# A change to a kernel

A Trainium2 kernel in raw Bass. Each change is traced through the code before it is run; then its result is given, and at the end why.

## The inputs

From the reference program:

~~~python
kernel_name = 'mk_cond_resid_d2_seqx_r8_5d1e61'
~~~

The reference program's inputs, by name, type and shape:

~~~text
x: float32 [32, 32, 512]
itok_Bx16_0_63: int32 [32, 16]
itok_B_207_1644: int32 [32]
itok_B_0_7: int32 [32]
L0_cond_Wq: float32 [4096, 512]
L0_cond_Wk: float32 [1024, 512]
L0_cond_Wv: float32 [1024, 512]
L0_cond_Wo: float32 [512, 4096]
L0_cond_q_norm_w: float32 [128]
L0_cond_k_norm_w: float32 [128]
L0_cond_k_cache: float32 [64, 32, 8, 128]
L0_cond_v_cache: float32 [64, 32, 8, 128]
L1_cond_W: float32 [512, 512]
L1_cond_Wr: float32 [8, 512]
L1_cond_A: float32 [8, 16, 512]
L1_cond_B: float32 [8, 512, 16]
~~~

## The kernel

This version passes the check below. Parts that the changes do not touch are left out, as marked.

~~~python
from contextlib import ExitStack
import concourse.bass as bass
from concourse import mybir
ALU = mybir.AluOpType
ACT = mybir.ActivationFunctionType
AX = mybir.AxisListType
F32 = mybir.dt.float32
# ... lines 8 to 13 stand in the diff
PAGES, PSIZE, NPP = 64, 32, 16
L = NPP * PSIZE
REP = HQ // HK
GK = 2
GROUPS = HK // GK
TILES = BATCH * SEQ // P
ROWS = P // SEQ
PAIRS = ROWS * GK
KC = HID // P
LC = L // P
PPC = P // PSIZE
KEYS = L + SEQ
HALVES = 10
# ... lines 27 to 32 stand in the diff
SCALE = 1.0 / float(D) ** 0.5
EPS = 1e-6
BIG = 1e30
# ... lines 36 to 40 left out
def walk(eng, body):
# ... lines 42 to 46 left out
        body(g, TILES - 1, final)
    with eng.Fori(0, GROUPS - 1) as g:
        group(g, False)
# ... lines 50 to 55 stand in the diff
        sb = lambda n, s, d=F32: ctx.enter_context(nc.sbuf_tensor(n, s, d))
        pb = lambda n, s: ctx.enter_context(nc.psum_tensor(n, s, F32))
        sem = lambda n: ctx.enter_context(nc.semaphore(n))
        w_hi = sb("w_hi", [P, NBLK, KC, 512], F32R)
        w_lo = sb("w_lo", [P, NBLK, KC, 512], F32R)
        wo_hi = sb("wo_hi", [P, GQ, HID], F32R)
        wo_lo = sb("wo_lo", [P, GQ, HID], F32R)
        stage = sb("stage", [P, 2, 2, 512])
# ... lines 64 to 68 left out
        rope_v = sb("rope_v", [P, 512])
# ... lines 70 to 77 left out
        qT_hi = sb("qT_hi", [P, GK, ROWS, REP, SEQ], F32R)
        qT_lo = sb("qT_lo", [P, GK, ROWS, REP, SEQ], F32R)
        kT = sb("kT", [P, ROWS, NPP + 1, 2, GK, SEQ], F32R)
# ... lines 81 to 89 stand in the diff
        oT_hi = sb("oT_hi", [P, GQ, P], F32R)
        oT_lo = sb("oT_lo", [P, GQ, P], F32R)
        mask = sb("mask", [P, ROWS, KEYS], BF16)
        y_tile = sb("y_tile", [P, HID])
# ... lines 94 to 97 left out
        norm_w = sb("norm_w", [P, 2, D])
        warm = sb("warm", [P, 1])
        minus_half = sb("minus_half", [P, REP])
        row_i = sb("row_i", [BATCH, 1], I32)
        row_f = sb("row_f", [BATCH, 1])
        pos = sb("pos", [P, TILES])
        in_page = sb("in_page", [P, 1])
        in_row = sb("in_row", [P, 1])
        lang_t = sb("lang_t", [P, TILES])
        v_base = sb("v_base", [P, BATCH * LC])
        step_idx = sb("step_idx", [P, ROWS * LC], I32)
        pages = sb("pages", [1, BATCH * NPP], I32)
        expert = sb("expert", [P, E_])
        mask_w = sb("mask_w", [P, 2, D])
        SX = pb("SX", [P, 1536])
        PT = pb("PT", [P, 1024])
# ... lines 114 to 124 stand in the diff
                 "l1_base l1_sum l1_out trig_w step_idx_ready base_ready warm").split()
# ... lines 126 to 131 stand in the diff
        lang_i = y_tile.bitcast(I32)[:, 384:384 + BATCH]
        CREDIT = 1
        MIN_CREDIT = 2
# ... lines 135 to 149 left out
        def three_pass(out_ps, lhs, rhs, n, first=0, stop_at=None):
# ... lines 151 to 157 left out
        wide = [bank(0), bank(1), bank(2), PT[:, 0:512], PT[:, 512:1024], O[:, :]]
# ... lines 159 to 161 left out
        SX_AT = (512 - 9 * SEQ, 1024 - 8 * SEQ)
# ... lines 163 to 168 left out
        def unit_views(ps, dst):
            src = ps.rearrange("p (h q s) -> p h q s", h=GK, q=UNIT_PAGES)
            return src, [dst[:, :, z, :, :].rearrange("p q h s -> p h q s") for z in range(2)]
        first_units = kT[:, :, :, :, :, :].rearrange("p b j z h s -> p (b j) z h s")
        def unit_split(u, startup):
            return first_units[:, u * UNIT_PAGES:(u + 1) * UNIT_PAGES] if startup else k_split[:, :, :, :, :]
# ... lines 175 to 179 left out
        def half_parts(m):
            if m < WO_FIRST:
                c = 2 * (m % 2)
                return tuple(w[:, m // 2, c:c + 2, :] for w in (w_hi, w_lo))
            c = 2 * (m - WO_FIRST)
            return tuple(w[:, c:c + 2, :] for w in (wo_hi, wo_lo))
# ... lines 186 to 191 left out
        def l1_stage(m):
            if m < 2:
                return stage[:, m, :, :]
            flat = stage[:, m % 2, :, :].rearrange("p c n -> p (c n)")
# ... lines 196 to 201 stand in the diff
            if not isinstance(t, int):
                return t + 1 if p == 1 else None
            if t == 0:
                return {2: 0, 3: 1}.get(p)
            return t + 1 if t < TILES - 1 and p == 1 else None
        def next_tile(g, t):
            return (g + 1, 0) if isinstance(t, int) and t == TILES - 1 else (g, t + 1)
        block = ctx.enter_context(nc.Block())
        @block.sync
        def _(sp):
            for s in credits:
# ... lines 213 to 219 stand in the diff
                c = m % 2
                sp.dma_start(stage[:, c, :, :], src.rearrange("a p n -> p (a n)").rearrange("p (c n) -> p c n", c=KC)
                             [:, 2 * c:2 * c + 2, :]).then_inc(sm["stage1_in" if c else "stage0_in"], 16)
            def next_half(g, m):
                sp.wait_ge(sm["w_lo_ready"], g * HALVES + m - 1)
                sp.nop(nofuse=True)
                load_half(g, m)
            def load_x(i, tn):
                sp.wait_ge(sm["x_ready"], i)
# ... lines 229 to 243 stand in the diff
                rows = mask_dram[bass.ds(t * ROWS + 2 * half, 2), :].rearrange("(a b) n -> a (b n)", a=1)
                sp.dma_start(mask[:, 2 * half:2 * half + 2, :].rearrange("p b n -> p (b n)"),
                             rows.to_broadcast([P, 2 * KEYS])).then_inc(sm["mask1_in" if half else "mask0_in"], 16)
            def load_kn(n, g, u):
                sp.wait_ge(sm["ku_done"], n)
                sp.nop(nofuse=True)
                sp.dma_start(kn[:, :, :], kv[bass.ds(g * TOKENS_CACHED + u * (2 * P), 2 * P), 0:GK * D]
                             .rearrange("(c p) n -> p c n", p=P)).then_inc(sm["kn_in"], 16)
            def store_unit(n, g, u, startup):
                sp.wait_ge(sm["ku_ready"], n + 1)
                sp.nop(nofuse=True)
                src = unit_split(u, startup)
                sp.dma_start(kT_dram[bass.ds(g * PAGES + u * UNIT_PAGES, UNIT_PAGES), :, :].rearrange("q d n -> d q n"),
                             src.rearrange("p q z h s -> p q (z h s)").bitcast(F32)).then_inc(sm["ku_stored"], 16)
# ... lines 258 to 295 stand in the diff
                last = final and fixed and t == TILES - 1
                gn, tn = next_tile(g, t)
                n_unit = UNITS + g * UNITS
# ... lines 299 to 303 left out
                if final and fixed and t == TILES - 2:
                    for m in range(2):
                        sp.wait_ge(sm["w_lo_ready"], GROUPS * HALVES + m - 1)
                        sp.dma_start(stage[:, m, :, :], w1T.rearrange("p (c n) -> p c n", c=KC)[:, 2 * m:2 * m + 2, :]
                                     ).then_inc(sm["stage1_in" if m else "stage0_in"], 16)
                sp.wait_ge(sm["y_stored"], (i + 1) * 16)
                sp.nop(nofuse=True)
                sp.dma_start(y_tile[:, :], y_rows[bass.ds(t, 1), :, :].rearrange("a p n -> p (a n)")
                             ).then_inc(sm["y_in"], 16)
# ... lines 313 to 319 stand in the diff
                    next_half(g, WO_FIRST + 2)
                    if not final:
                        load_kn(n_unit + 1, g + 1, 1)
# ... lines 323 to 329 stand in the diff
                        store_unit(n_unit, g + 1, 0, False)
                        load_kn(n_unit + 2, g + 1, 2)
                        store_unit(n_unit + 1, g + 1, 1, False)
# ... lines 333 to 343 left out
                if final and fixed and t == TILES - 2:
                    sp.wait_ge(sm["w_lo_ready"], GROUPS * HALVES + 1)
                    sp.dma_start(l1_stage(2), aT.rearrange("p (c n) -> p c n", c=KC)).then_inc(sm["stage0_in"], 16)
# ... lines 347 to 357 stand in the diff
                if last:
                    for b in range(ROWS):
                        n = 1 if b == ROWS - 1 else 2
                        sp.wait_ge(sm["pv_done"], CREDIT + i * PAIRS + b * GK + GK)
# ... lines 362 to 364 left out
                sp.wait_ge(sm["y_added"], CREDIT + i + 1)
# ... lines 366 to 375 left out
        def _(pe):
            xs = lambda c: (x_hi[:, c, :], x_lo[:, c, :])
            def proj(i, k, part, wcount):
                first, n = part
                if first == 0:
                    if k == 0:
                        pe.wait_ge(sm["x_ready"], i + 1)
                    pe.wait_ge(sm["raw_ready"], i * NBLK + k)
                    pe.wait_ge(sm["w_lo_ready"], wcount + 2 * k + 2)
                mm = three_pass(PROJ[:, :], xs, lambda c: (w_hi[:, k, c, :], w_lo[:, k, c, :]), n, first, KC - 1)
                if first + n == KC:
                    mm.then_inc(sm["proj_done"], 1)
            def turn_unit(ps, src):
                for h in range(GK):
                    for c in range(2):
                        at = (h * 2 + c) * P
# ... lines 392 to 406 left out
            def score(i, p):
# ... lines 408 to 416 left out
                for k, (j0, j1) in enumerate(parts_of_score(p)):
                    pe.wait_ge(sm["min_ready"], n + 1 + k)
                    k_hi, k_lo = (kT[:, b, j0:j1, z, h, :] for z in range(2))
                    at = SX_AT[p % 2] + j0 * SEQ
# ... lines 421 to 444 left out
            def project_out(i, h, wcount):
                if h == 0:
                    pe.wait_ge(sm["y_added"], CREDIT + i)
                pe.wait_ge(sm["w_lo_ready"], wcount + 2 * h)
                pe.wait_ge(sm["o_ready"], CREDIT + i * PAIRS + PAIRS - GK + h + 1)
                mm = three_pass(MISC[:, :], lambda c: (oT_hi[:, c, :], oT_lo[:, c, :]),
                                lambda c: (wo_hi[:, c, :], wo_lo[:, c, :]), REP, h * REP, GQ - 1)
# ... lines 452 to 463 stand in the diff
            pe.wait_ge(sm["kT_new_ready"], 1)
            turn_q(0, 0)
            pe.wait_ge(sm["raw_ready"], NBLK)
            turn_q(0, 1)
            pe.wait_ge(sm["ku_ready"], UNITS)
            score(0, 0)
            score(0, 1)
            def body(g, t, final):
                i = g * TILES + t
                fixed = isinstance(t, int)
                end_of_group = fixed and t == TILES - 1
                last = final and end_of_group
# ... lines 476 to 564 left out
            for t in range(TILES):
                if t + 4 < TILES:
                    dense(t + 4)
                up(t)
                if t + 2 < TILES:
# ... lines 570 to 587 stand in the diff
                act.wait_ge(sm["trig"], 2 * n + 2)
                nc.scalar.activation(cos[:, ts, :], cos[:, ts, :], ACT.Sin).then_inc(sm["const_ready"], 1)
            def take_block(i, k):
# ... lines 591 to 612 left out
            def take_qT(i, h):
                act.wait_ge(sm["q_turned"], i * GK + h + 1)
                src = PROJ if h else MISC
# ... lines 616 to 631 left out
            def round_half(n, m, hi, src):
                act.wait_ge(sm["stage1_in" if m % 2 else "stage0_in"], (n // 2 + m // 2 + 1) * 16)
                nc.scalar.activation(hi, src, ACT.Copy).then_inc(sm["w_hi_ready"], 1)
            def round_weights(g, t, p, final):
                for m in range(HALVES):
# ... lines 637 to 643 left out
                        act.wait_ge(sm["proj_done"], (g + 1) * TILES * NBLK - NBLK + m // 2 + 1)
                    round_half(group * HALVES, m, half_parts(m)[0], stage[:, m % 2, :, :])
                for m in range(4):
# ... lines 647 to 683 stand in the diff
                        square_block(i + 1, 2)
                        take_kT_new(i + 1)
                    if p + 2 < PAIRS:
                        exponent(i, p + 2)
                    elif p == PAIRS - 2 and not last:
                        exponent(i + 1, 0)
# ... lines 690 to 695 stand in the diff
                    if not last and p == 2:
                        take_block(i + 1, 1)
# ... lines 698 to 725 left out
        def _(dve):
            V = nc.vector
            count = [0]
            def setup(ins):
                count[0] += 1
                ins.then_inc(sm["setup"], 1)
                dve.wait_ge(sm["setup"], count[0])
            def rest_half(n, m, lo, hi, src):
                dve.wait_ge(sm["w_hi_ready"], n + m + 1)
                dve.wait_ge(sm["w_lo_ready"], n + m)
                V.tensor_tensor(lo, src, hi.bitcast(F32), ALU.subtract).then_inc(sm["w_lo_ready"], 1)
            def rest_weights(g, t, p, final):
                for m in range(HALVES):
# ... lines 739 to 741 left out
                    hi, lo = half_parts(m)
                    rest_half((g if own else g + 1) * HALVES, m, lo, hi, stage[:, m % 2, :, :])
                for m in range(4):
# ... lines 745 to 754 stand in the diff
                V.tensor_tensor(lo, src, hi.bitcast(F32), ALU.subtract).then_inc(sm["ku_ready"], 1)
            def split_x(i):
                dve.wait_ge(sm["xT_in"], (i + 1) * 16)
                dve.wait_ge(sm["proj_done"], i * NBLK)
                V.tensor_copy(x_hi[:, :, :], x_raw[:, :, :]).then_inc(sm["x_hi_ready"], 1)
                dve.wait_ge(sm["x_hi_ready"], i + 1)
                V.tensor_tensor(x_lo[:, :, :], x_raw[:, :, :], x_hi[:, :, :].bitcast(F32), ALU.subtract
                                ).then_inc(sm["x_ready"], 1)
            def rotate(i, k):
                dve.wait_ge(sm["raw_ready"], i * NBLK + k + 1)
                dve.wait_ge(sm["sum_ready"], i * NBLK + k)
                dve.wait_ge(sm["rot_ready"], i * NBLK + k)
                dve.wait_ge(sm["table_ready"], (i + 1) * 8)
                n, tc = (GK, 2) if k == 0 else (REP, 0)
                w = n * D
                V.tensor_tensor(rope_u[:, 0:w].rearrange("p (r d) -> p r d", d=D), raw[:, 0:w].rearrange("p (r d) -> p r d", d=D),
                                table[:, tc:tc + 1, :].to_broadcast([P, n, D]), ALU.mult)
                r4 = lambda a: a[:, 0:w].rearrange("p (r f d) -> p r f d", r=n, f=2)
                for f in range(2):
                    last = V.tensor_tensor(r4(rope_v)[:, :, f, :], r4(raw)[:, :, 1 - f, :],
                                           table[:, tc + 1:tc + 2, f * 64:(f + 1) * 64].to_broadcast([P, n, 64]), ALU.mult)
                last.then_inc(sm["uv_ready"], 1)
# ... lines 777 to 793 left out
            def take_o(i, p):
                b, h = p // GK, p % GK
                dve.wait_ge(sm["pv_done"], CREDIT + i * PAIRS + p + 1)
                src = O[:, 0:P].rearrange("p (r s) -> p r s", r=REP)
                hi = oT_hi[:, h * REP:(h + 1) * REP, b * SEQ:(b + 1) * SEQ]
                lo = oT_lo[:, h * REP:(h + 1) * REP, b * SEQ:(b + 1) * SEQ]
# ... lines 800 to 802 left out
            def rest_kT_new(i):
                dve.wait_ge(sm["kT_new_hi_ready"], i + 1)
                V.tensor_tensor(kT[:, :, NPP, 1, :, :], MISC[:, 0:GK * P].rearrange("p (h b s) -> p b h s", h=GK, b=ROWS),
                                kT[:, :, NPP, 0, :, :].bitcast(F32), ALU.subtract).then_inc(sm["kT_new_ready"], 1)
            def rest_qT(i, h):
                dve.wait_ge(sm["qT_hi_ready"], i * GK + h + 1)
                turned = lambda q: q[:, h, :, :, :].rearrange("p b r s -> p r b s")
                src = PROJ if h else MISC
                V.tensor_tensor(turned(qT_lo), src[:, :].rearrange("p (r b s) -> p r b s", r=REP, b=ROWS),
                                turned(qT_hi).bitcast(F32), ALU.subtract).then_inc(sm["qT_ready"], 1)
            def add_y(i, dst):
# ... lines 814 to 843 stand in the diff
                                          ALU.mult))
                for part in parts:
                    dst, quarter, add = ((sin, 0.0, 0.0), (cos, 0.25, 1.5707963267948966))[part]
# ... lines 847 to 849 left out
                    setup(V.tensor_scalar(turns, turns, -MAGIC, None, ALU.add))
                    setup(V.scalar_tensor_tensor(d, turns, -TWO_PI_1, ang, ALU.mult, ALU.add))
                    setup(V.scalar_tensor_tensor(d, turns, -TWO_PI_2, d, ALU.mult, ALU.add))
# ... lines 853 to 894 stand in the diff
                    if not last and p == 4:
                        rest_qT(i + 1, 0)
                    if not last and p == 5:
# ... lines 898 to 910 left out
                if not last:
                    rest_qT(i + 1, 1)
                    normalise(i + 1, 0)
                take_o(i, PAIRS - 1)
                if not last:
                    minimum(i + 1, 1)
                if not (final and fixed and t >= TILES - 2):
                    split_x(i + 2)
                if fixed:
                    rest_weights(g, t, PAIRS - 1, final)
                add_y(i, y_all[:, TILES - 1, :] if last else y_tile[:, :])
# ... lines 922 to 967 left out
            for t in range(TILES):
                dve.wait_ge(sm["l1_base"], t + 1)
                V.tensor_tensor(y_all[:, t, :], wide[t % 6], y_all[:, t, :], ALU.add).then_inc(sm["l1_sum"], 1)
# ... lines 971 to 973 left out
        def _(pool):
            G = nc.gpsimd
            G.memset(ident[:, :], 0.0).then_inc(sm["ident_ready"], 1)
            pool.wait_ge(sm["ident_ready"], 1)
            G.affine_select(out=ident[:, :], in_=ident[:, :], compare_op=ALU.not_equal, fill=1.0, base=0,
# ... lines 979 to 986 stand in the diff
                for c in range(first, first + n):
                    G.indirect_dma_start(v_rows[:, b, c, :], None, v_half[:, :],
                                         bass.IndirectOffsetOnAxis(ap=step_idx[:, b * LC + c:b * LC + c + 1], axis=0)
                                         ).then_inc(v_in[b], 16)
# ... lines 991 to 1009 left out
            def make_rstd(i, k):
                n = GK if k == 0 else REP
                nth = i * NBLK + k + 1
                pool.wait_ge(sm["rot_ready"], nth - 1)
                pool.wait_ge(sm["sq_ready"], nth)
                pool.nop(nofuse=True)
                G.tensor_scalar(meansq[:, 0:n], sumsq[:, k, 0:n], 1.0 / D, EPS, ALU.mult, ALU.add
                                ).then_inc(sm["ms_ready"], 1)
                pool.wait_ge(sm["ms_ready"], nth)
                G.tensor_tensor(rstd[:, 0:n], meansq[:, 0:n], minus_half[:, 0:n], ALU.pow).then_inc(sm["pow_ready"], 1)
            def rotate_sum(i, k):
                n = GK if k == 0 else REP
                nth = i * NBLK + k + 1
                pool.wait_ge(sm["uv_ready"], nth)
                pool.nop(nofuse=True)
                w = n * D
                G.tensor_tensor(rope_u[:, 0:w], rope_u[:, 0:w], rope_v[:, 0:w], ALU.add).then_inc(sm["sum_ready"], 1)
                pool.wait_ge(sm["sum_ready"], nth)
                pool.wait_ge(sm["pow_ready"], nth)
                if k == 0:
                    pool.wait_ge(sm["kT_new_done"], i)
                    dst = k_rot[:, :]
                else:
                    pool.wait_ge(sm["q_turned"], i * GK + k - 1)
                    dst = q_rot[:, :]
                G.tensor_tensor(dst.rearrange("p (r d) -> p r d", d=D), rope_u[:, 0:w].rearrange("p (r d) -> p r d", d=D),
                                rstd[:, 0:n].rearrange("p (r a) -> p r a", a=1).to_broadcast([P, n, D]), ALU.mult
                                ).then_inc(sm["rot_ready"], 1)
            def keep_v(i):
                pool.wait_ge(sm["raw_ready"], i * NBLK + 1)
                pool.wait_ge(sm["pv_done"], CREDIT + i * PAIRS)
                pool.nop(nofuse=True)
                G.tensor_copy(v_new[:, :], v_next[:, :]).then_inc(sm["v_new_ready"], 1)
            def rest_half(m):
# ... lines 1044 to 1051 stand in the diff
                G.tensor_scalar(mask_w[:, z, 0:64], norm_w[:, z, 0:64], 1.0, 0.0, ALU.mult, ALU.add).then_inc(sm["trig_w"], 1)
                G.tensor_scalar(mask_w[:, z, 64:128], norm_w[:, z, 64:128], -1.0, 0.0, ALU.mult, ALU.add).then_inc(sm["trig_w"], 1)
            pool.wait_ge(sm["trig_w"], 5)
            rest_half(2)
            rest_half(3)
            pool.wait_ge(sm["const_ready"], 2)
# ... lines 1058 to 1073 stand in the diff
                fixed = isinstance(t, int)
                last = final and fixed and t == TILES - 1
                tn = 0 if fixed and t == TILES - 1 else t + 1
# ... lines 1077 to 1099 left out
def kernel(x, itok_Bx16_0_63, itok_B_207_1644, itok_B_0_7, L0_cond_Wq, L0_cond_Wk, L0_cond_Wv, L0_cond_Wo,
# ... lines 1101 to 1110 left out
    kv = np.concatenate([k4, v4], axis=2).transpose(1, 0, 2).reshape(GROUPS * TOKENS_CACHED, 2 * GK * D)
# ... lines 1112 to 1122 left out
    inv_freq = np.float32(1.0) / np.power(10000.0, exponents.astype(np.float64)).astype(np.float32)
    ins = dict(
        xT=xT, x=x2, kv=kv, wqkv=np.stack(blocks), wo=wo_l,
        block_table=np.asarray(itok_Bx16_0_63).reshape(1, -1), seqlens=np.asarray(itok_B_207_1644).reshape(1, -1),
        lang=np.asarray(itok_B_0_7).reshape(1, -1), qw=np.asarray(L0_cond_q_norm_w).reshape(1, -1),
        kw=np.asarray(L0_cond_k_norm_w).reshape(1, -1), inv_freq=inv_freq.reshape(1, -1),
# ... lines 1129 to 1137 left out
    y_dram = nc.dram_tensor("y_running", (BATCH * SEQ, HID), F32, kind="Internal").ap()
# ... lines 1139 to 1141 left out
~~~

## The check

Each version is built for the chip and then run in the instruction-level simulator with its race detector on. The run must end, and the outputs must be finite and agree with the reference within bounds. A version can fail by a data race, a semaphore race, a deadlock, NaN or inf, wrong values, a read of memory that it has not written, or a refusal by the build. The simulator fills memory that was never written with NaN and refuses most reads of bytes that still belong to an earlier tile.

## Change 1, to the kernel above

~~~diff
--- before.py
+++ after.py
@@ -8,6 +8,7 @@
 F32R = mybir.dt.float32r
 I32 = mybir.dt.int32
 BF16 = mybir.dt.bfloat16
+U8 = mybir.dt.uint8
 P = 128
 BATCH, SEQ, HID = 32, 32, 512
 D, HQ, HK = 128, 32, 8
@@ -27,6 +28,8 @@
 PARTS = GROUPS * HALVES + 4
 UNITS = PAGES // 8
 UNIT_PAGES = PAGES // UNITS
+SP_PAGES = 12
+ACT_PAGES = NPP - SP_PAGES
 NBLK = 3
 GQ = GK * REP
 TOKENS_CACHED = PAGES * PSIZE
@@ -50,6 +53,7 @@
     group(GROUPS - 1, True)
 def program(nc, xT, x, kv, wqkv, wo, block_table, seqlens, lang, qw, kw, inv_freq, w1T, aT, bT, out, y_dram):
     kT_dram = nc.dram_tensor("kT_pages", (GROUPS * PAGES, D, 2 * GK * PSIZE), F32, kind="Internal").ap()
+    kT_bytes = kT_dram.rearrange("q d n -> (q d n)").bitcast(U8)
     mask_dram = nc.dram_tensor("mask_rows", (BATCH, KEYS), BF16, kind="Internal").ap()
     ctx = ExitStack()
     with ctx:
@@ -81,9 +85,10 @@
         v_rows = sb("v_rows", [P, ROWS, LC, GK * D])
         kn = sb("kn", [P, 2, GK * D])
         k_split = sb("k_split", [P, UNIT_PAGES, 2, GK, PSIZE], F32R)
-        scores = sb("scores", [P, 2, KEYS])
+        soft = sb("soft", [P, 2 * KEYS + 2 * (L + P)])
+        scores = soft[:, 0:2 * KEYS].rearrange("p (a n) -> p a n", a=2)
+        probs = soft[:, 2 * KEYS:].rearrange("p (a n) -> p a n", a=2)
         min_all = sb("min_all", [P, PAIRS])
-        probs = sb("probs", [P, 2, L + P])
         den = sb("den", [P, PAIRS])
         rden = sb("rden", [P, PAIRS])
         pT = sb("pT", [P, L + P])
@@ -114,11 +119,11 @@
         O = pb("O", [P, 512])
         PROJ = pb("PROJ", [P, 512])
         MISC = pb("MISC", [P, 512])
-        names = ("consts_in bt_in pages_in ident_ready iota_ready setup trig const_ready idx_ready scratch_free "
-                 "stage0_in stage1_in w_hi_ready w_lo_ready xT_in x_hi_ready x_ready y_init y_in y_added y_stored "
+        names = ("pos_in consts_in bt_in pages_in ident_ready iota_ready setup trig const_ready idx_ready scratch_free "
+                 "stage0_in stage1_in w1_in w_hi_ready w_lo_ready xT_in x_hi_ready x_ready y_init y_in y_added y_stored "
                  "proj_done raw_ready sq_ready ms_ready pow_ready uv_ready sum_ready rot_ready table_ready "
                  "kT_new_done kT_new_hi_ready kT_new_ready q_turned qT_hi_ready qT_ready v_new_ready "
-                 "kn0a_in kn0b_in kn_in ku_done ku_hi ku_ready ku_stored mask_made mask_stored mask0_in mask1_in "
+                 "kn_in ku_done ku_hi ku_ready ku_stored pages_ready pages_read mask_made mask_stored mask0_in mask1_in "
                  "s_done min_ready exp_done rden_ready probs_ready "
                  "pT_done pT_ready pv_done o_hi_ready o_ready y_done "
                  "l1_turned l1_thi l1_tlo l1_h l1_hcopy l1_g l1_e l1_gh l1_ghT l1_ghThi l1_ghTlo "
@@ -126,6 +131,7 @@
         sm = {n: sem(n) for n in names}
         v_in = [sem(f"v_in{b}") for b in range(ROWS)]
         kT_in = [sem(f"kT_in{b}") for b in range(ROWS)]
+        kn0_in = [sem(f"kn0_in{c}") for c in range(4)]
         l1_y_in = [sem(f"l1_y{b}_in") for b in range(ROWS)]
         freq = y_tile[:, 288:288 + D // 2]
         seq_i = y_tile.bitcast(I32)[:, 352:352 + BATCH]
@@ -196,6 +202,15 @@
             if m == 2:
                 return flat[:, 0:KC * (ER + E_)].rearrange("p (c n) -> p c n", c=KC)
             return flat[:, 0:HID]
+        w1_stage = soft[:, 0:KC * 512].rearrange("p (c n) -> p c n", c=KC)
+        small = soft[:, KC * 512:KC * 512 + 2 * (D // 2)].rearrange("p (a n) -> p a n", a=2)
+        pages_i = kn.bitcast(I32).rearrange("p c n -> p (c n)")
+        pages_f = pT[:, 0:BATCH * NPP]
+        PAGE_BYTES = D * 2 * GK * PSIZE * 4
+        def fetch_page(eng, b, j, reg):
+            at = eng.snap(reg, min_val=0, max_val=(GROUPS * PAGES - 1) * PAGE_BYTES)
+            eng.dma_start(kT[:, b, j, :, :, :].rearrange("p z h s -> p (z h s)").bitcast(U8),
+                          kT_bytes[bass.ds(at, PAGE_BYTES)].rearrange("(d n) -> d n", d=D)).then_inc(kT_in[b], 16)
         BLOCK_AT = (1, 3, 5)
         L1_SUB = 10
         def unit_at(t, p):
@@ -213,7 +228,9 @@
                 sp.sem_inc(s, CREDIT)
             sp.sem_inc(sm["min_ready"], MIN_CREDIT)
             sp.sem_inc(sm["y_stored"], 16)
-            page = [sp.alloc_register(f"page{j}") for j in range(NPP)]
+            page = [sp.alloc_register(f"page{j}") for j in range(2 * SP_PAGES)]
+            for half in range(2):
+                sp.sem_inc(sm["stage1_in" if half else "stage0_in"], 16)
             def load_half(g, m):
                 src = (wqkv[bass.ds(g * NBLK + m // 2, 1), :, :] if m < WO_FIRST
                        else wo[bass.ds(g * 2 + (m - WO_FIRST) // 2, 1), :, :])
@@ -229,15 +246,14 @@
                 sp.nop(nofuse=True)
                 sp.dma_start(x_raw[:, :, :], xT[bass.ds(tn, 1), :, :].rearrange("a p n -> p (a n)")
                              .rearrange("p (c n) -> p c n", c=KC)).then_inc(sm["xT_in"], 16)
-            def load_pages(i, g, t, b):
+            def read_pages(t, half):
+                at = t * ROWS * NPP + half * 2 * NPP
+                sp.reg_load(page, pages[0:1, bass.ds(at, 2 * NPP)].rearrange("a (b j) -> a b j", b=2)[:, :, 0:SP_PAGES])
+            def load_pages(i, b):
                 sp.wait_ge(sm["s_done"], (i - 1) * PAIRS + b * GK + GK)
                 sp.nop(nofuse=True)
-                sp.reg_load(page, pages[0:1, bass.ds((t * ROWS + b) * NPP, NPP)])
-                for j in range(NPP):
-                    row = sp.snap(page[j], min_val=0, max_val=PAGES - 1)
-                    sp.dma_start(kT[:, b, j, :, :, :].rearrange("p z h s -> p (z h s)").bitcast(F32),
-                                 kT_dram[bass.ds(g * PAGES + row, 1), :, :].rearrange("a d n -> d (a n)")
-                                 ).then_inc(kT_in[b], 16)
+                for j in range(SP_PAGES):
+                    fetch_page(sp, b, j, page[b % 2 * SP_PAGES + j])
             def load_mask(i, t, half):
                 sp.wait_ge(sm["min_ready"], MIN_CREDIT + (i - 1) * PAIRS + half * PAIRS // 2 + PAIRS // 2)
                 sp.nop(nofuse=True)
@@ -258,38 +274,35 @@
             sp.dma_start(x_raw[:, :, :], xT[0, :, :].rearrange("p (c n) -> p c n", c=KC)).then_inc(sm["xT_in"], 16)
             load_half(0, 0)
             load_half(0, 1)
+            sp.dma_start(w1_stage, wqkv[1, :, :].rearrange("p (c n) -> p c n", c=KC)).then_inc(sm["w1_in"], 16)
             sp.dma_start(pages[:, :], block_table[:, :]).then_inc(sm["pages_in"], 16)
-            next_half(0, 2)
-            next_half(0, 3)
             sp.wait_ge(sm["x_ready"], 1)
             sp.dma_start(x_raw[:, :, :], xT[1, :, :].rearrange("p (c n) -> p c n", c=KC)).then_inc(sm["xT_in"], 16)
-            for u in range(4):
+            sp.wait_ge(sm["w_lo_ready"], 2)
+            load_half(0, 4)
+            load_half(0, 5)
+            sp.dma_start(pages_i, block_table.to_broadcast([P, BATCH * NPP])).then_inc(sm["bt_in"], 16)
+            for u in range(UNITS):
                 store_unit(u, 0, u, True)
-            next_half(0, 4)
-            next_half(0, 5)
-            for u in range(4, UNITS):
-                store_unit(u, 0, u, True)
-            sp.wait_ge(sm["mask_made"], 1)
-            sp.dma_start(mask_dram[:, :], y_tile.bitcast(BF16)[0:BATCH, 0:KEYS]).then_inc(sm["mask_stored"], 16)
-            sp.wait_ge(sm["pages_in"], 16)
+            sp.wait_ge(sm["pages_ready"], 1)
             sp.wait_ge(sm["ku_stored"], 16 * UNITS)
             for b in range(ROWS):
-                sp.reg_load(page, pages[0:1, b * NPP:(b + 1) * NPP])
-                for j in range(NPP):
-                    row = sp.snap(page[j], min_val=0, max_val=PAGES - 1)
-                    sp.dma_start(kT[:, b, j, :, :, :].rearrange("p z h s -> p (z h s)").bitcast(F32),
-                                 kT_dram[bass.ds(row, 1), :, :].rearrange("a d n -> d (a n)")).then_inc(kT_in[b], 16)
+                if b % 2 == 0:
+                    read_pages(0, b // 2)
+                for j in range(SP_PAGES):
+                    fetch_page(sp, b, j, page[b % 2 * SP_PAGES + j])
                 if b == 0:
+                    sp.wait_ge(sm["mask_made"], 1)
+                    sp.dma_start(mask_dram[:, :], y_tile.bitcast(BF16)[0:BATCH, 0:KEYS]).then_inc(sm["mask_stored"], 16)
+                    next_half(0, 6)
+                    next_half(0, 7)
                     sp.wait_ge(sm["mask_stored"], 16)
                     for half in range(2):
                         sp.dma_start(mask[:, 2 * half:2 * half + 2, :].rearrange("p b n -> p (b n)"),
                                      mask_dram[2 * half:2 * half + 2, :].rearrange("(a b) n -> a (b n)", a=1)
                                      .to_broadcast([P, 2 * KEYS])).then_inc(sm["mask1_in" if half else "mask0_in"], 16)
-            next_half(0, 6)
-            next_half(0, 7)
-            sp.dma_start(y_dram[:, :], x[:, :]).then_inc(sm["y_init"], 16)
             sp.wait_ge(sm["y_init"], 16)
-            sp.wait_ge(sm["trig"], 4)
+            sp.wait_ge(sm["trig"], 4 + ROWS)
             def body(g, t, final):
                 i = g * TILES + t
                 fixed = isinstance(t, int)
@@ -313,7 +326,10 @@
                 if not last:
                     if fixed and t == TILES - 1:
                         sp.wait_ge(sm["ku_stored"], (g + 2) * 16 * UNITS)
-                    load_pages(i + 1, gn, tn, 0)
+                        sp.wait_ge(sm["pages_ready"], g + 2)
+                        sp.nop(nofuse=True)
+                    read_pages(tn, 0)
+                    load_pages(i + 1, 0)
                 if not (final and fixed and t >= TILES - 2):
                     load_x(i + 2, (t + 2) % TILES if fixed else t + 2)
                 if fixed and t == 0:
@@ -323,7 +339,7 @@
                 if not final and fixed and t == TILES - 1:
                     next_half(g + 1, 5)
                 if not last:
-                    load_pages(i + 1, gn, tn, 1)
+                    load_pages(i + 1, 1)
                     load_mask(i + 1, tn, 0)
                 if not final:
                     if fixed and t == 0:
@@ -347,11 +363,14 @@
                     sp.wait_ge(sm["w_lo_ready"], GROUPS * HALVES + 2)
                     sp.dma_start(l1_stage(3), bT[:, :]).then_inc(sm["stage1_in"], 16)
                 if not last:
-                    load_pages(i + 1, gn, tn, 2)
+                    read_pages(tn, 1)
+                    if not final and fixed and t == TILES - 2:
+                        sp.sem_inc(sm["pages_read"], 1)
+                    load_pages(i + 1, 2)
                 if not final and fixed and t == TILES - 1:
                     next_half(g + 1, WO_FIRST + 1)
                 if not last:
-                    load_pages(i + 1, gn, tn, 3)
+                    load_pages(i + 1, 3)
                     load_mask(i + 1, tn, 1)
                 if not final and fixed and t == TILES - 2:
                     next_half(g + 1, 4)
@@ -452,12 +471,13 @@
                 if h == GK - 1:
                     mm.then_inc(sm["y_done"], 1)
             pe.wait_ge(sm["ident_ready"], 2)
-            proj(0, 0, (0, KC), 0)
             for u in range(UNITS):
-                pe.wait_ge(sm["kn0b_in" if u >= 4 else "kn0a_in"], 16)
+                pe.wait_ge(kn0_in[u // 2], 16)
                 if u >= 6:
                     pe.wait_ge(sm["ku_ready"], u - 5)
                 turn_unit(wide[u % 6], v_rows[:, u // 2, 2 * (u % 2):2 * (u % 2) + 2, :])
+                if u == 3:
+                    proj(0, 0, (0, KC), 0)
             proj(0, 1, (0, KC), 0)
             proj(0, 2, (0, KC), 0)
             turn_k(0)
@@ -570,18 +590,22 @@
                     turn_gh(t + 2)
         @block.scalar
         def _(act):
-            act.dma_start(freq[:, :], inv_freq.to_broadcast([P, D // 2])).then_inc(sm["consts_in"], 16)
-            act.dma_start(seq_i[:, :], seqlens.to_broadcast([P, BATCH])).then_inc(sm["consts_in"], 16)
+            act.dma_start(seq_i[:, :], seqlens.to_broadcast([P, BATCH])).then_inc(sm["pos_in"], 16)
+            act.dma_start(freq[:, :], inv_freq.to_broadcast([P, D // 2])).then_inc(sm["pos_in"], 16)
+            for c in range(4):
+                act.dma_start(v_rows[:, c, :, :], kv[c * 4 * P:(c + 1) * 4 * P, 0:GK * D].rearrange("(c p) n -> p c n", p=P)
+                              ).then_inc(kn0_in[c], 16)
+            act.dma_start(norm_w[:, 0, :], qw.to_broadcast([P, D])).then_inc(sm["consts_in"], 16)
+            act.dma_start(norm_w[:, 1, :], kw.to_broadcast([P, D])).then_inc(sm["consts_in"], 16)
             act.dma_start(row_i[:, :], seqlens.rearrange("a b -> b a")).then_inc(sm["consts_in"], 16)
             act.dma_start(lang_i[:, :], lang.to_broadcast([P, BATCH])).then_inc(sm["consts_in"], 16)
-            act.dma_start(norm_w[:, 0, :], qw.to_broadcast([P, D])).then_inc(sm["consts_in"], 16)
-            act.dma_start(norm_w[:, 1, :], kw.to_broadcast([P, D])).then_inc(sm["consts_in"], 16)
-            for half in range(2):
-                act.dma_start(v_rows[:, 2 * half:2 * half + 2, :, :].rearrange("p b c n -> p (b c) n"),
-                              kv[half * 8 * P:(half + 1) * 8 * P, 0:GK * D].rearrange("(c p) n -> p c n", p=P)
-                              ).then_inc(sm["kn0b_in" if half else "kn0a_in"], 16)
-            act.dma_start(probs.bitcast(I32)[:, 0, 0:BATCH * NPP], block_table.to_broadcast([P, BATCH * NPP])
-                          ).then_inc(sm["bt_in"], 16)
+            page = [act.alloc_register(f"act_page{j}") for j in range(ROWS * ACT_PAGES)]
+            def read_pages(t):
+                at = bass.ds(t * ROWS * NPP, ROWS * NPP)
+                act.reg_load(page, pages[0:1, at].rearrange("a (b j) -> a b j", b=ROWS)[:, :, SP_PAGES:NPP])
+            def load_pages(b, first, n):
+                for j in range(first, first + n):
+                    fetch_page(act, b, SP_PAGES + j, page[b * ACT_PAGES + j])
             def sines(n, ts):
                 act.wait_ge(sm["trig"], 2 * n + 1)
                 nc.scalar.activation(sin[:, ts, :], sin[:, ts, :], ACT.Sin).then_inc(sm["const_ready"], 1)
@@ -647,37 +671,63 @@
                     if final and (t, p) == L1_HI_AT[m]:
                         act.wait_ge(sm["proj_done"], GROUPS * TILES * NBLK - NBLK + max(m - 1, 0) + 1)
                         round_half(GROUPS * HALVES, m, l1_parts(m)[0], l1_stage(m))
-            def startup_halves(m):
-                for m in (m, m + 1):
-                    round_half(0, m, half_parts(m)[0], stage[:, m % 2, :, :])
+            def startup_block(k, src):
+                for half in range(2):
+                    c = 2 * half
+                    nc.scalar.activation(w_hi[:, k, c:c + 2, :], src(half), ACT.Copy).then_inc(sm["w_hi_ready"], 1)
             def startup_unit(u):
                 take_unit(u, wide[u % 6], unit_split(u, True), True)
-            startup_halves(0)
-            for u in range(4):
+            act.wait_ge(sm["setup"], 1)
+            nc.scalar.activation(warm[:, :], minus_half[:, 0:1], ACT.Sin).then_inc(sm["warm"], 1)
+            for half in range(2):
+                act.wait_ge(sm["stage1_in" if half else "stage0_in"], 32)
+            startup_block(0, lambda half: stage[:, half, :, :])
+            sines(0, slice(0, 1))
+            for u in range(2):
+                startup_unit(u)
+            act.wait_ge(sm["w1_in"], 16)
+            startup_block(1, lambda half: w1_stage[:, 2 * half:2 * half + 2, :])
+            for u in range(2, 4):
                 startup_unit(u)
             take_block(0, 0)
             square_block(0, 0)
-            startup_halves(2)
             for u in range(4, UNITS):
                 startup_unit(u)
-            sines(0, slice(0, 1))
-            startup_halves(4)
+            act.dma_start(y_dram[:, :], x[:, :]).then_inc(sm["y_init"], 16)
+            for half in range(2):
+                act.wait_ge(sm["stage1_in" if half else "stage0_in"], 48)
+            startup_block(2, lambda half: stage[:, half, :, :])
             take_block(0, 1)
             square_block(0, 1)
+            act.wait_ge(sm["pages_ready"], 1)
+            act.wait_ge(sm["ku_stored"], 16 * UNITS)
+            read_pages(0)
+            load_pages(0, 0, ACT_PAGES)
             take_block(0, 2)
             square_block(0, 2)
-            act.wait_ge(sm["ku_stored"], 16 * UNITS)
             take_kT_new(0)
             take_qT(0, 0)
             sines(1, slice(1, TILES))
+            act.wait_ge(sm["warm"], 1)
+            nc.scalar.activation(warm[:, :], minus_half[:, 0:1], ACT.Exp).then_inc(sm["warm"], 1)
             take_qT(0, 1)
-            act.wait_ge(sm["setup"], 3)
-            nc.scalar.activation(warm[:, :], minus_half[:, 0:1], ACT.Exp).then_inc(sm["warm"], 1)
             exponent(0, 0)
+            for b in range(1, ROWS):
+                load_pages(b, 0, ACT_PAGES)
             exponent(0, 1)
             def body(g, t, final):
                 i = g * TILES + t
                 last = final and isinstance(t, int) and t == TILES - 1
+                tn = next_tile(g, t)[1]
+                if not last:
+                    if isinstance(t, int) and t == TILES - 1:
+                        act.wait_ge(sm["ku_stored"], (g + 2) * 16 * UNITS)
+                        act.wait_ge(sm["pages_ready"], g + 2)
+                        act.nop(nofuse=True)
+                    if ACT_PAGES:
+                        read_pages(tn)
+                    if not final and isinstance(t, int) and t == TILES - 2:
+                        act.sem_inc(sm["pages_read"], 1)
                 for p in range(PAIRS):
                     take_pT(i, p)
                     if not last and p == 5:
@@ -690,6 +740,11 @@
                         take_qT(i + 1, 1)
                     elif not last:
                         exponent(i + 1, 1)
+                    if not last:
+                        if p % 2 == 0:
+                            act.wait_ge(sm["s_done"], i * PAIRS + p + GK)
+                            act.nop(nofuse=True)
+                        load_pages(p // 2, p % 2 * (ACT_PAGES // 2), ACT_PAGES // 2)
                     if not last and p == 0:
                         take_block(i + 1, 0)
                         square_block(i + 1, 0)
@@ -745,10 +800,12 @@
                     if final and (t, p) == L1_LO_AT[m]:
                         hi, lo = l1_parts(m)
                         rest_half(GROUPS * HALVES, m, lo, hi, l1_stage(m))
-            def startup_halves(m):
-                for m in (m, m + 1):
-                    hi, lo = half_parts(m)
-                    rest_half(0, m, lo, hi, stage[:, m % 2, :, :])
+            def startup_rest(k, src):
+                dve.wait_ge(sm["w_hi_ready"], 2 * k + 2)
+                dve.wait_ge(sm["w_lo_ready"], 2 * k)
+                V.tensor_tensor(w_lo[:, k, :, :], src, w_hi[:, k, :, :].bitcast(F32), ALU.subtract
+                                ).then_inc(sm["w_lo_ready"], 2)
+            stage_block = stage[:, :, :, :].rearrange("p a c n -> p (a c) n")
             def rest_unit(n, ps, dst):
                 dve.wait_ge(sm["ku_hi"], n + 1)
                 src, (hi, lo) = unit_views(ps, dst)
@@ -814,30 +871,18 @@
                 dve.wait_ge(sm["y_done"], CREDIT + i + 1)
                 dve.wait_ge(sm["y_in"], (i + 1) * 16)
                 V.tensor_tensor(dst, y_tile[:, :], MISC[:, :], ALU.add).then_inc(sm["y_added"], 1)
-            V.memset(probs[:, :, KEYS:L + P], 0.0)
+            setup(V.memset(minus_half[:, :], -0.5))
             split_x(0)
-            startup_halves(0)
-            for u in range(4):
-                rest_unit(u, wide[u % 6], unit_split(u, True))
-            dve.wait_ge(sm["consts_in"], 96)
-            dve.wait_ge(sm["iota_ready"], 3)
-            setup(V.memset(minus_half[:, :], -0.5))
-            setup(V.tensor_copy(row_f[:, :], row_i[:, :]))
-            seq_f, lang_f = rope_v[:, 0:BATCH], rope_v[:, BATCH:2 * BATCH]
-            setup(V.tensor_copy(seq_f, seq_i[:, :]))
-            setup(V.tensor_copy(lang_f, lang_i[:, :]))
             per_row = lambda a, j: a[j * SEQ:(j + 1) * SEQ, :].rearrange("p (t j) -> p t j", j=ROWS)[:, :, j]
+            dve.wait_ge(sm["pos_in"], 32)
+            dve.wait_ge(sm["iota_ready"], 2 + ROWS)
             for j in range(ROWS):
-                q = slice(j * SEQ, (j + 1) * SEQ)
-                setup(V.tensor_copy(pos[q, :], per_row(seq_f, j)))
-                setup(V.tensor_copy(lang_t[q, :], per_row(lang_f, j)))
-                setup(V.tensor_scalar(in_page[q, :], in_page[q, :], float(-j * SEQ), None, ALU.add))
+                setup(V.tensor_copy(pos[j * SEQ:(j + 1) * SEQ, :], per_row(seq_i, j)))
             setup(V.tensor_scalar(pos[:, :], pos[:, :], in_page[:, 0:1], None, ALU.add))
             half_d = D // 2
-            def angles(ts, parts=(0, 1)):
+            def angles(ts, scratch, parts=(0, 1)):
                 n = ts.stop - ts.start
-                ang = scores[:, 0, 0:n * half_d].rearrange("p (t n) -> p t n", t=n)
-                turns = scores[:, 1, 0:n * half_d].rearrange("p (t n) -> p t n", t=n)
+                ang, turns = (scratch[:, a, 0:n * half_d].rearrange("p (t n) -> p t n", t=n) for a in range(2))
                 if 0 in parts:
                     setup(V.tensor_tensor(ang, pos[:, ts].rearrange("p (t a) -> p t a", a=1).to_broadcast([P, n, half_d]),
                                           freq[:, :].rearrange("p (a n) -> p a n", a=1).to_broadcast([P, n, half_d]),
@@ -853,42 +898,56 @@
                     setup(V.scalar_tensor_tensor(d, turns, -TWO_PI_3, d, ALU.mult, ALU.add))
                     setup(V.tensor_scalar(d, d, add, PI_LOW, ALU.add, ALU.min))
                     V.tensor_scalar(d, d, -PI_LOW, None, ALU.max).then_inc(sm["trig"], 1)
-            angles(slice(0, 1))
-            for u in range(4, UNITS):
+            angles(slice(0, 1), small)
+            startup_rest(0, stage_block)
+            for u in range(UNITS):
                 rest_unit(u, wide[u % 6], unit_split(u, True))
+            dve.wait_ge(sm["pages_in"], 16)
+            V.tensor_scalar(pages[:, :], pages[:, :], float(PAGE_BYTES), None, ALU.mult).then_inc(sm["pages_ready"], 1)
+            dve.wait_ge(sm["w_lo_ready"], 4)
+            startup_rest(2, stage_block)
+            dve.wait_ge(sm["trig"], 2)
+            rotate(0, 0)
+            dve.wait_ge(sm["consts_in"], 64)
+            setup(V.tensor_copy(row_f[:, :], row_i[:, :]))
             mask_row = y_tile.bitcast(BF16)[0:BATCH, 0:KEYS]
             setup(V.memset(mask_row[:, L:KEYS], 0.0))
             V.tensor_scalar(mask_row[:, 0:L], pT[0:BATCH, 0:L], row_f[:, 0:1], BIG, ALU.is_ge, ALU.mult
                             ).then_inc(sm["mask_made"], 1)
+            dve.wait_ge(sm["mask_made"], 1)
+            rotate(0, 1)
+            V.memset(probs[:, :, KEYS:L + P], 0.0)
+            angles(slice(1, TILES), scores, (0,))
+            rest_kT_new(0)
+            rest_qT(0, 0)
+            rotate(0, 2)
+            angles(slice(1, TILES), scores, (1,))
             dve.wait_ge(sm["bt_in"], 16)
-            pages_f = probs[:, 1, 0:BATCH * NPP]
             setup(V.tensor_scalar(in_row[:, :], in_page[:, :], 2.0, 1.0, ALU.mult, ALU.add))
-            setup(V.tensor_copy(pages_f, probs.bitcast(I32)[:, 0, 0:BATCH * NPP]))
+            setup(V.tensor_copy(pages_f, pages_i))
             for j in range(PPC):
                 q = slice(j * PSIZE, (j + 1) * PSIZE)
                 V.tensor_scalar(v_base[q, :], pages_f[q, :].rearrange("p (a j) -> p a j", j=PPC)[:, :, j],
                                 float(2 * PSIZE), in_row[q, 0:1], ALU.mult, ALU.add).then_inc(sm["idx_ready"], 1)
-            dve.wait_ge(sm["trig"], 2)
-            rotate(0, 0)
-            startup_halves(4)
-            rotate(0, 1)
-            angles(slice(1, TILES), (0,))
-            rotate(0, 2)
-            rest_kT_new(0)
-            rest_qT(0, 0)
-            angles(slice(1, TILES), (1,))
             rest_qT(0, 1)
             dve.wait_ge(sm["trig"], 4)
             minimum(0, 0)
             split_x(1)
             normalise(0, 0)
             minimum(0, 1)
+            for j in range(ROWS):
+                V.tensor_copy(lang_t[j * SEQ:(j + 1) * SEQ, :], per_row(lang_i, j)).then_inc(sm["trig"], 1)
             def body(g, t, final):
                 i = g * TILES + t
                 fixed = isinstance(t, int)
                 last = final and fixed and t == TILES - 1
                 for p in range(PAIRS - 2):
                     normalise(i, p + 1)
+                    if not final and fixed and t == TILES - 1 and p == 1:
+                        dve.wait_ge(sm["pages_read"], 2 * g + 2)
+                        dve.nop(nofuse=True)
+                        V.tensor_scalar(pages[:, :], pages[:, :], float(PAGES * PAGE_BYTES), None, ALU.add
+                                        ).then_inc(sm["pages_ready"], 1)
                     if not last and p in BLOCK_AT:
                         rotate(i + 1, BLOCK_AT.index(p))
                     minimum(i, p + 2)
@@ -979,8 +1038,11 @@
                             pattern=[[-1, P]], channel_multiplier=1).then_inc(sm["ident_ready"], 1)
             G.iota(pT[:, 0:L], [[1, L]], base=0, channel_multiplier=0, allow_small_or_imprecise_dtypes=True
                    ).then_inc(sm["iota_ready"], 1)
-            G.iota(in_page[:, :], [[0, 1]], base=0, channel_multiplier=1, allow_small_or_imprecise_dtypes=True
-                   ).then_inc(sm["iota_ready"], 1)
+            for j in range(ROWS):
+                pool.wait_ge(sm["iota_ready"], j + 1)
+                G.iota(in_page[j * SEQ:(j + 1) * SEQ, :], [[0, 1]], base=0, channel_multiplier=1,
+                       allow_small_or_imprecise_dtypes=True).then_inc(sm["iota_ready"], 1)
+            pool.wait_ge(sm["iota_ready"], 1 + ROWS)
             G.iota(expert[:, :], [[1, E_]], base=0, channel_multiplier=0, allow_small_or_imprecise_dtypes=True
                    ).then_inc(sm["iota_ready"], 1)
             def gather(b, first, n):
@@ -1044,8 +1106,9 @@
                 hi, lo = half_parts(m)
                 pool.wait_ge(sm["w_hi_ready"], m + 1)
                 pool.wait_ge(sm["w_lo_ready"], m)
-                G.tensor_tensor(lo, stage[:, m % 2, :, :], hi.bitcast(F32), ALU.subtract).then_inc(sm["w_lo_ready"], 1)
-            pool.wait_ge(sm["consts_in"], 96)
+                G.tensor_tensor(lo, w1_stage[:, 2 * (m % 2):2 * (m % 2) + 2, :], hi.bitcast(F32), ALU.subtract
+                                ).then_inc(sm["w_lo_ready"], 1)
+            pool.wait_ge(sm["consts_in"], 64)
             G.tensor_scalar(norm_w[:, 0, :], norm_w[:, 0, :], -SCALE, 0.0, ALU.mult, ALU.add).then_inc(sm["trig_w"], 1)
             pool.wait_ge(sm["trig_w"], 1)
             for z in range(2):
@@ -1058,16 +1121,15 @@
             make_table(0, 0)
             make_rstd(0, 0)
             rotate_sum(0, 0)
+            make_rstd(0, 1)
+            rotate_sum(0, 1)
+            make_rstd(0, 2)
+            rotate_sum(0, 2)
             pool.wait_ge(sm["idx_ready"], PPC)
             pool.wait_ge(sm["ku_done"], UNITS)
             take_indices(0, 0, ROWS - 1, 1)
-            gather(0, 0, LC)
-            make_rstd(0, 1)
-            rotate_sum(0, 1)
-            gather(1, 0, LC)
-            make_rstd(0, 2)
-            rotate_sum(0, 2)
-            gather(2, 0, LC)
+            for b in range(ROWS - 1):
+                gather(b, 0, LC)
             pool.wait_ge(sm["const_ready"], 4)
             def body(g, t, final):
                 i = g * TILES + t
~~~

### Trace

1. Hunks in order.
- `U8`, `SP_PAGES=12`, `ACT_PAGES=4`, and a byte view `kT_bytes` of `kT_dram`.
- `scores` and `probs` become views of one tensor `soft`, with the same total size.
- Semaphores: new `pos_in w1_in pages_ready pages_read kn0_in[0..3]`; `kn0a_in` and `kn0b_in` are removed.
- New aliases: `w1_stage` and `small` in `soft`, `pages_i` in `kn`, `pages_f` in `pT`; new `fetch_page`.
- SP: 24 page registers, +16 on both stage semaphores, `read_pages`, reordered start-up, wait `trig >= 4+ROWS`.
- PE: `proj(0,0)` moves after unit 3.
- ACT: new loads, 16 registers, page fetches, the `y_dram` initialisation.
- DVE: `startup_rest`, scaling of `pages` in place, reordered set-up.
- Pool: `in_page` iota per quadrant, `rest_half` reads `w1_stage`, gathers move later.

2. Constants. ROWS=4, PAIRS=8, TILES=8, GROUPS=4, KC=4, L=512, KEYS=544, UNITS=8, HALVES=10, PPC=4. PAGE_BYTES = 128·128·4 = 65536. `soft` has 1088+1280 = 2368 columns. `w1_stage` is 0..2048, `small` 2048..2176, `scores` 0..1088, `probs` 1088..2368. `pages_i` has 2·256 = 512 = BATCH·NPP columns, and it fits.

3. Stage counts. The credit gives 16. Halves 0/1 bring it to 32 and halves 4/5 to 48, matching ACT's waits at 32 and 48. Half 6 brings 64, and `round_half` waits (0+3+1)·16 = 64. The credit stands in for halves 2/3, so the later counts hold.

4. `w_lo_ready`. `startup_rest(0)` gives 2. Pool `rest_half(2)` waits for 2 and gives 3, then `rest_half(3)` gives 4. `startup_rest(2)` waits for 4 and gives 6. SP waits for 2 before overwriting `stage`; that count follows `w_hi_ready >= 2`, so ACT's reads are done as well. `next_half(0,6)` waits for 5, which the jump 4→6 crosses. Only one increment can cross 5, so the wait is unambiguous; it sits inside a +2 step, which is a minor doubt.

5. `w1_stage` against its aliases. ACT reads it after `w1_in`, and Pool reads it after `w_hi_ready`. DVE writes `scores` through `angles(..., scores)` and memsets `probs[:, :, 544:640]`, which is columns 1632..1728, inside `w1_stage`. Both come after `dve.wait_ge(sm["w_lo_ready"], 4)`, so the readers have finished. `small` lies outside `w1_stage`. The second memset range, 2272..2368, misses `small`. Later `probs` writes by `exponent` and `normalise` cover 0..544 of each half and come after the scores.

6. `pages` scaling. The largest value is 255·65536 < 2^24, so it is exact in fp32. It equals `max_val`. The group offset is now added by DVE, `PAGES*PAGE_BYTES`, at t=7, p=1, after `pages_read >= 2g+2`. SP and ACT each increment once at t=6, after their last `read_pages` for tile 7. At t=7 both wait for `pages_ready >= g+2` before reading tile 0. The next increments come a group later, behind that wait. For g=0 the wait is 2, and for g=2 it is 6. Register loads and `sem_inc` both run on the sequencer; whether the load is complete at the increment, the Trainium skill does not say.

7. `kT_in[b]` totals: 12+4 = 16 DMAs per tile, 256 as before. ACT's fetches for tile i+1 wait for `s_done >= i*8+p+2` at even p, which means scores of row p/2 are finished. SP waits for the same value. No increment for the next tile arrives before PE has passed its wait.

8. Start-up fetch into `kT`, which aliases `first_units`: both queues wait for `ku_stored >= 128`. ACT fetches row 0 before `exponent(0,0)`; pairs 0 and 1 are both row 0, so there is no cycle. Rows 1..3 are issued before the body.

9. Start-up cycles. PE `proj(0,0)` needs `w_lo_ready >= 2`, and DVE gives it after `angles`, without PE. PE unit 6 needs `ku_ready >= 1`, from DVE's `rest_unit(0)`. ACT's `take_block(0,0)` comes after unit 3 and needs only that proj. Pool waits for `consts_in >= 64`, four ACT DMAs. `rotate(0,1)` waits for `sum_ready`/`rot_ready >= 1` from Pool. Pool's `idx_ready` wait now follows `rotate_sum(0,2)`, and DVE raises it after `rotate(0,2)`. SP waits for `mask_made` after issuing `bt_in`. No cycle appears.

10. `kn` alias. SP writes `pages_i`; DVE reads it after `bt_in`. The next writer is `load_kn(n_unit, …)` in the first body trip, after `ku_done >= 8`. SP's `trig >= 8` comes before the body. Those DVE increments follow `setup(V.tensor_copy(pages_f, pages_i))`, which waits for its own completion. That closes it.

11. `pT` alias. The iota in `pT` is read by the mask op, and `dve.wait_ge(sm["mask_made"], 1)` comes before the `pages_f` write. `pT` is next written by ACT's `take_pT(0,0)`, downstream of `normalise(0,0)`, which follows the `v_base` ops on DVE. Between them lie `minimum(0,0)` and waits on later DVE increments, such as `x_hi_ready` in `split_x(1)`. The body of `take_pT` is left out.

12. `iota_ready`. The order is pT 1, four quadrant iotas 2..5, expert 6, each behind a wait for the previous count. DVE waits for 6. Do the sliced iotas number channels from 0 within each slice? The removed `-j*SEQ` correction needs that; the Trainium skill does not say. If numbering were absolute, `pos` and the indices would be wrong.

13. `trig`. `angles(0:1)` gives 1 and 2, and the two later parts give 3 and 4. In the first `angles` call, part 0's increment is followed by `setup` ops that wait on later instructions. DVE waits for 2 before `rotate(0,0)` and for 4 before `minimum(0,0)`. The four `lang_t` copies then give 5..8 with no wait between them, and only the total of 8 is waited for. SP's overwrite of `y_tile` (holding `freq`, `seq_i`, `lang_i`, mask) comes after 8 and after `mask_stored`.

14. `y_tile` regions. The mask occupies bf16 0..544, which is fp32 0..272; `freq` starts at 288. They are disjoint.

15. `warm`. `minus_half` is now the first `setup`, and ACT waits for `setup >= 1`. The second write waits for `warm >= 1`. An earlier Sin table load affects timing only.

16. `v_rows` reuse. Gathers wait for `ku_done >= 8`. PE waits on `kn0_in[u//2]`, one DMA each, with shape 4·128 tokens × 256 columns.

17. `probs` overlay on `small`. The second-half columns 1728..2272 include `small`, which is last used by `angles(0:1)` through `setup` waits. The final op there touches `d`, not scratch. The pad memset has no increment of its own, but `setup` waits follow it on DVE before `normalise`.

18. Build. ACT now holds 16 more registers, SP 8 more, and `reg_load` uses a strided pattern. The register limit is not given. `sines(0)` sits after `startup_block(0)` and needs only DVE's `trig`.

19. Forecast. No fault certain on every schedule was found. The riskiest new access is the in-place add on `pages` against the register loads, closed by `dve.wait_ge(sm["pages_read"], 2 * g + 2)`. Remaining possibilities, in order: a reported race on the aliases or register loads, a build refusal over registers, a complaint about the wait at 5 inside the +2 step, and iota numbering. A pass is the likelier outcome.

Verdict before the run: it passes the check (chance of passing: 62 in 100).

### Result

The version deadlocked.

~~~text
DeadlockException: Deadlock detected!
simulate(): machine quiescent with 7 timeline(s) still parked — deadlock:
  Core 0: ACT waits for DVE, DVE waits for PE, PE waits for ACT.
  The program has branches, so an instruction said to be still to come may never run.
  Core 0: ACT is stuck at I-5528 (EventSemaphore, just before kernel.py:605): pages_ready (Sem144) is 1 and must be >= 2. DVE I-7104 (TensorScalarPtr, kernel.py:949) would add 1, but comes 10 instructions after I-7084, where DVE is stuck.
  Core 0: DVE is stuck at I-7084 (TensorCopy, kernel.py:857): pv_done (Sem157) is 57 and must be >= 58. PE I-2061 (Matmult, kernel.py:462) adds 1 on each pass of its loop, and PE is stuck in that loop at I-3085; 63 more instructions would add to it.
  Core 0: PE is stuck at I-3085 (EventSemaphore, just before kernel.py:458): pT_ready (Sem156) is 56 and must be >= 57. ACT I-4889 (Activation, kernel.py:651) adds 1 on each pass of its loop, and ACT is stuck in that loop at I-5528; 63 more instructions would add to it.
  Core 0: PL is stuck at I-8598 (EventSemaphore, just before kernel.py:1078): sq_ready (Sem125) is 24 and must be >= 25. ACT I-4919 (Activation, kernel.py:629) adds 1 on each pass of its loop, and ACT is stuck in that loop at I-5528; 20 more instructions would add to it.
  Core 0: SP is stuck at I-1049 (EventSemaphore, just before kernel.py:251): pages_ready (Sem144) is 1 and must be >= 2. DVE I-7104 (TensorScalarPtr, kernel.py:949) would add 1, but comes 10 instructions after I-7084, where DVE is stuck.
~~~

## Trying a fix

ACT and SP wait for `pages_ready >= 2`; SP's line is a consequence, while the cycle runs ACT, DVE, PE. At tile 7 of group 0, ACT waits for `g + 2` before its pair loop, hence before `take_pT(7, 0)`, which would raise `pT_ready` from 56 to 57. PE needs that 57 to bring `pv_done` to 1+56+1 = 58. DVE is parked on 58 in `take_o(7, 0)`, ten instructions before the add on `pages`, which the change put at `p == 1`. A repair must raise `pages_ready` before any work that needs tile 7's `pT`. At `p == 0` the add follows only `normalise(7, 1)`, fed by the `exponent(i + 1, 1)` of tile 6, and `pages_read`, raised in tile 6. One condition thus releases both queues, and their waits stay.

~~~diff
--- before.py
+++ after.py
@@ -944,5 +944,5 @@
                 for p in range(PAIRS - 2):
                     normalise(i, p + 1)
-                    if not final and fixed and t == TILES - 1 and p == 1:
+                    if not final and fixed and t == TILES - 1 and p == 0:
                         dve.wait_ge(sm["pages_read"], 2 * g + 2)
                         dve.nop(nofuse=True)
~~~

The add now precedes `take_o(7, 0)`, so ACT can reach `take_pT(7, 0)`. Both `pages_read` increments come in tile 6 after the last reads for tile 7, and the printed SP waits before them need only tile 6 work; the counts stay 2, 4 and 6. The risks are a left-out SP wait in tile 6 that needs DVE's tile 7, and a fault later in the run, which has not yet passed a group boundary. A pass is likelier. Chance of passing: 77 in 100.

The patched version passed the check.

The pass confirms that with the add at `p == 0` every group boundary is crossed; a chip was not tried. The patch cures the cycle and gives up only DVE's later wait on `pages_read`. "A repair must raise" is too strong: by the printed order, both ACT waits, with `read_pages` behind them, could also follow pair 0's `take_pT` and `exponent(i, 2)`, ahead of its `load_pages` (not run). The message reports the three waits of the cycle and their counts. The bodies of `take_pT` and `normalise`, and `take_o`'s call, are left out, so which calls hold those waits and increments, and what feeds `normalise(7, 1)`, is inferred.

## Why change 1 failed

The rule comes from the code and the message: a wait never ends if its only remaining increment depends on work queued behind that wait. The earlier kernel had no `pages_ready`; it added `g * PAGES` at the fetch, so ACT's pair loop waited for no such add.

A chip would hang too: the Trainium skill, Debugging Trainium Hangs, lists unsatisfiable semaphore waits as a cause of hangs.

The trace in hindsight. Step 6 held both ends: the add "at t=7, p=1" and "At t=7 both wait for `pages_ready >= g+2` before reading tile 0". It tested them only as a race guard and assumed that DVE can reach p=1 while ACT waits. Step 9, "Start-up cycles", never entered the loop body.

The printed code showed the danger even without `take_o`. The add follows `normalise(i, p + 1)` for pair 2, while `exponent(i, p + 2)` for that pair lies inside ACT's blocked loop. `normalise` likely depends on it; its body is left out.

Step 19's "No fault certain on every schedule was found" missed a certain one, at the very access it called riskiest. Its other worries (registers, the wait at 5, iota numbering) did not stop the patched version, whose lines there are unchanged, from being built and passing in the simulator.

To carry over. When a change adds a wait to an engine's queue, find the increments that could meet it and list what each producing engine must pass first. If the wait cannot be met without work that the waiting engine issues after it, needed directly or through other engines, the kernel deadlocks.
